# A change to a kernel

A Trainium2 kernel in Tile. Each change is traced through the code before it is run; then its result is given, and at the end why.

## The inputs

From the reference program:

~~~python
kernel_name = 'mk_recurrent_d1_jaxref_r4_cfdb0b'
_drawn_inputs = setup_inputs
def setup_inputs(seed: int=0):
    np.random.seed(seed)
    _w = jnp.asarray
    def _L0_attn_setup():
        import jax, jax.numpy as jnp
        import numpy as np
        B, T, D, H = (4, 512, 256, 16)
        HD = D // H
        def l2_norm(x, eps=1e-12):
            return x / jnp.maximum(jnp.linalg.norm(x, axis=-1, keepdims=True), eps)
        key = jax.random.key(seed)
        ks = jax.random.split(key, 11)
        std = 0.02
        w = lambda k, shape: jax.random.normal(k, shape, jnp.float32) * std
        return dict(x=jax.random.normal(ks[0], (B, T, D), jnp.float32), Wq=w(ks[1], (D, D)), Wk=w(ks[2], (D, D)), Wv=w(ks[3], (D, D)), Wgamma=w(ks[4], (D, H)), Wf1=w(ks[5], (D, HD)), Wf2=w(ks[6], (HD, D)), Wog1=w(ks[7], (D, HD)), Wog2=w(ks[8], (HD, D)), norm_w=jnp.ones((D,), jnp.float32), Wo=w(ks[9], (D, D)))
    _L0_attn_in = _L0_attn_setup()
    def _L0_ffn_setup():
        import jax, jax.numpy as jnp
        import numpy as np
        B, S, D = (2, 512, 256)
        E, K, DFF = (8, 2, 4 * 256)
        EPS_GATE = 1e-08
        EPS_LN = 1e-05
        key = jax.random.key(seed)
        ks = jax.random.split(key, 4)
        scaled = lambda k, shape, fan: jax.random.normal(k, shape, jnp.float32) / np.sqrt(fan).astype(np.float32)
        return {'x': jax.random.normal(ks[0], (B, S, D), jnp.float32), 'Wg': scaled(ks[1], (D, E), D), 'bg': jnp.zeros((E,), jnp.float32), 'W1': scaled(ks[2], (E, D, DFF), D), 'b1': jnp.zeros((E, DFF), jnp.float32), 'W2': scaled(ks[3], (E, DFF, D), DFF), 'b2': jnp.zeros((E, D), jnp.float32), 'gamma': jnp.ones((D,), jnp.float32), 'beta': jnp.zeros((D,), jnp.float32)}
    _L0_ffn_in = _L0_ffn_setup()
    _d = {'L0_attn_x': _L0_attn_in['x'], 'L0_attn_Wq': _L0_attn_in['Wq'], 'L0_attn_Wk': _L0_attn_in['Wk'], 'L0_attn_Wv': _L0_attn_in['Wv'], 'L0_attn_Wgamma': _L0_attn_in['Wgamma'], 'L0_attn_Wf1': _L0_attn_in['Wf1'], 'L0_attn_Wf2': _L0_attn_in['Wf2'], 'L0_attn_Wog1': _L0_attn_in['Wog1'], 'L0_attn_Wog2': _L0_attn_in['Wog2'], 'L0_attn_norm_w': _L0_attn_in['norm_w'], 'L0_attn_Wo': _L0_attn_in['Wo'], 'L0_ffn_Wg': _L0_ffn_in['Wg'], 'L0_ffn_bg': _L0_ffn_in['bg'], 'L0_ffn_W1': _L0_ffn_in['W1'], 'L0_ffn_b1': _L0_ffn_in['b1'], 'L0_ffn_W2': _L0_ffn_in['W2'], 'L0_ffn_b2': _L0_ffn_in['b2'], 'L0_ffn_gamma': _L0_ffn_in['gamma'], 'L0_ffn_beta': _L0_ffn_in['beta']}
    _x0 = _d['L0_attn_x']
    _d['L0_attn_x'] = jax.random.normal(jax.random.fold_in(jax.random.key(seed), 1), (8, 512, 256), dtype=_x0.dtype)
    del _x0
    return _d
def setup_inputs(seed=0):
    import zlib
    import numpy as np
    out = dict(_drawn_inputs(seed))
    spreads = {'L0_attn_norm_w': (1.0, 0.2),
     'L0_ffn_bg': (0.0, 0.1),
     'L0_ffn_b1': (0.0, 0.365),
     'L0_ffn_b2': (0.0, 0.1),
     'L0_ffn_gamma': (1.0, 0.2),
     'L0_ffn_beta': (0.0, 0.404)}
    factors = {'L0_attn_Wgamma': 8.0,
     'L0_attn_Wf1': 8.0,
     'L0_attn_Wf2': 8.0,
     'L0_attn_Wog1': 8.0,
     'L0_attn_Wog2': 8.0}
    for name, (base, spread) in spreads.items():
        noise = np.random.default_rng([zlib.crc32(name.encode()), seed]).standard_normal(out[name].shape)
        drawn = base * np.exp(spread * noise) if base else spread * noise
        out[name] = jnp.asarray(drawn.astype(out[name].dtype))
    for name, factor in factors.items():
        out[name] = (out[name] * factor).astype(out[name].dtype)
    return out
~~~

## The kernel

This version passes the check below.

~~~python
from contextlib import ExitStack
import concourse.bass as bass
import concourse.tile as tile
from concourse import mybir
from concourse.masks import make_identity
from concourse._compat import with_exitstack
F32 = mybir.dt.float32
I32 = mybir.dt.int32
AF = mybir.ActivationFunctionType
ALU = mybir.AluOpType
AX = mybir.AxisListType
PSUM = bass.MemoryType.PSUM
DRAM = bass.MemoryType.DRAM
P = 128
NB = 64
CS = [16, 16, 16, 16, 16, 16, 16, 16]
HB = 4
EARLY = 50.0
PART = 0.75
TS = 256
@with_exitstack
def recurrent_attn_moe_kernel(
    ctx: ExitStack,
    tc: tile.TileContext,
    x: bass.AP,
    Wq: bass.AP,
    Wk: bass.AP,
    Wv: bass.AP,
    Wgamma: bass.AP,
    Wf1: bass.AP,
    Wf2: bass.AP,
    Wog1: bass.AP,
    Wog2: bass.AP,
    norm_w: bass.AP,
    Wo: bass.AP,
    Wg: bass.AP,
    bg: bass.AP,
    W1: bass.AP,
    b1: bass.AP,
    W2: bass.AP,
    b2: bass.AP,
    gamma: bass.AP,
    beta: bass.AP,
    out: bass.AP,
):
    nc = tc.nc
    B, T, D = x.shape
    H = Wgamma.shape[1]
    HD = D // H
    E, _, DFF = W1.shape
    KD = D // P
    NF = DFF // P
    NTB = T // NB
    NP = B * NB // P
    NT = NTB * NP
    HP = P // HD
    SB = HB * HD
    NSB = P // SB
    NX = 2 * NT * P // TS + E - 1
    assert B * H == P and KD == 2 and 2 * NB == P and B * NB == 512 and NP == 4
    assert len(CS) == NTB and NSB <= 4 and 2 * SB <= P
    const = ctx.enter_context(tc.tile_pool(name="const", bufs=1))
    dram = ctx.enter_context(tc.tile_pool(name="dram", bufs=1, space=DRAM))
    ps_c = ctx.enter_context(tc.tile_pool(name="ps_c", bufs=1, space=PSUM))
    ps_p = ctx.enter_context(tc.tile_pool(name="ps_p", bufs=4, space=PSUM))
    def bank(name):
        return ps_p.tile([P, 512], F32, tag="ps", name=name)
    ident = const.tile([P, P], F32, name="ident")
    make_identity(nc, ident)
    eps = const.tile([P, 1], F32, name="eps")
    nc.gpsimd.memset(eps, 1e-5)
    ones = const.tile([P, P], F32, name="ones")
    nc.gpsimd.memset(ones, 1.0)
    upper = const.tile([P, P], F32, name="upper")
    nc.gpsimd.affine_select(
        upper, ones, pattern=[[1, P]], base=0, channel_multiplier=-1,
        compare_op=ALU.is_gt, fill=0.0,
    )
    heads = const.tile([P, HB], F32, name="heads")
    nc.vector.tensor_reduce(
        heads,
        ident.rearrange("p (s h k) -> p h s k", h=HB, k=HD),
        AX.XY,
        ALU.add,
    )
    xs_dram = dram.tile([NX * TS, D], F32, name="xs_dram")
    y_dram = dram.tile([NX * TS, D], F32, name="y_dram")
    kqd_d, g_d, og_d, v_d, fq_d, pc_d, kt_d, ro_d, o_d = ([] for _ in range(9))
    for s, C in enumerate(CS):
        for to, shape, name in (
            (kqd_d, [3, P, HD, NB], "kqd"),
            (g_d, [P, NB], "g"),
            (og_d, [HD, B * NB], "og"),
            (v_d, [B // 2, NB, 2, D], "v"),
            (fq_d, [P, HD, 2 * NB], "fq"),
            (pc_d, [P, HD, NB // C], "pc"),
            (kt_d, [NB, P, HD], "kt"),
            (ro_d, [B // 2, NB // C, 2 * C, 2 * D], "ro"),
            (o_d, [P, NB, HD], "o"),
        ):
            to.append(dram.tile(shape, F32, name=f"{name}_{s}"))
    cw = const.tile([P, NT, E], F32, name="cw")
    share = const.tile([P, 2, NT], F32, name="share")
    slot = const.tile([P, 2, NT], I32, name="slot")
    owner = const.tile([P, NX], I32, name="owner")
    bias = const.tile([P, NX, NF], F32, name="bias")
    wo_sb = const.tile([P, KD, D], F32, name="wo_sb")
    wog2_sb = const.tile([HD, D], F32, name="wog2_sb")
    b2_sb = const.tile([E, D], F32, name="b2_sb")
    gam_sb = const.tile([P, D], F32, name="gam_sb")
    bet_sb = const.tile([P, D], F32, name="bet_sb")
    bg_sb = const.tile([P, E], F32, name="bg_sb")
    sp = ctx.enter_context(tc.tile_pool(name="inner", bufs=2))
    PC = ps_c.tile([P, 4, 4, P], F32, name="PC")
    nc.vector.memset(PC, 0.0)
    def rows_of(ap, s, bb):
        return ap.rearrange("(c bb) t d -> bb t c d", bb=2)[bb, s * NB : (s + 1) * NB]
    prologue = ctx.enter_context(ExitStack())
    tokens = prologue.enter_context(tc.tile_pool(name="tokens", bufs=1, side="right"))
    xn = tokens.tile([P, NT, D], F32, name="xn")
    b1T = tokens.tile([P, E * NF], F32, name="b1T")
    projecting = ExitStack()
    setup = projecting.enter_context(tc.tile_pool(name="setup", bufs=2, side="right"))
    def load_weight(name, w, n):
        t = setup.tile([P, KD, n], F32, name=name, bufs=1)
        nc.sync.dma_start(t, w.rearrange("(j p) n -> p j n", p=P))
        return t
    def load_tokens(s):
        for bb in range(2):
            nc.sync.dma_start(
                xn[bb * NB : (bb + 1) * NB, s * NP : (s + 1) * NP], rows_of(x, s, bb)
            )
    def norm(s):
        xt = xn[:, s * NP : (s + 1) * NP]
        mv = setup.tile([P, NP, 2], F32, name="mv")
        for n in range(NP):
            st = setup.tile([P, 6], F32, name="st", bufs=4)
            nc.vector.bn_stats(st, xt[:, n])
            nc.vector.bn_aggr(mv[:, n], st)
        rstd = setup.tile([P, NP], F32, name="rstd")
        nc.scalar.activation(rstd, mv[:, :, 1], AF.Sqrt, bias=eps)
        nc.vector.reciprocal(rstd, rstd)
        for n in range(NP):
            nc.vector.tensor_scalar(
                xt[:, n], xt[:, n], mv[:, n, 0:1], rstd[:, n : n + 1],
                ALU.subtract, ALU.mult,
            )
    wfg_sb = setup.tile([P, KD, 64 + HD], F32, name="wfg_sb", bufs=1)
    nc.gpsimd.memset(wfg_sb, 0.0)
    load_tokens(0)
    for lo, w in ((0, Wf1), (32, Wgamma), (64, Wog1)):
        nc.sync.dma_start(
            wfg_sb[:, :, lo : lo + HD], w.rearrange("(j p) n -> p j n", p=P)
        )
    wf2_sb = setup.tile([HD, D], F32, name="wf2_sb", bufs=1)
    nc.sync.dma_start(wf2_sb, Wf2)
    wk_sb = load_weight("wk_sb", Wk, D)
    wq_sb = load_weight("wq_sb", Wq, D)
    wg_sb = load_weight("wg_sb", Wg, E)
    load_tokens(1)
    wv_sb = load_weight("wv_sb", Wv, D)
    for s in range(2, NTB):
        load_tokens(s)
    nc.sync.dma_start(bg_sb, bg.partition_broadcast(P))
    b1r = setup.tile([E * NF, P], F32, name="b1r", bufs=1)
    nc.sync.dma_start(b1r, b1.rearrange("e (f p) -> (e f) p", p=P))
    zero = setup.tile([P, 2 * D], F32, name="zero", bufs=1)
    nc.gpsimd.memset(zero, 0.0)
    rows = xs_dram.rearrange("(n p r) d -> p n (r d)", p=P, r=2)
    for i in range(0, NX, 13):
        to = rows[:, i : i + 13]
        nc.sync.dma_start(to, zero.unsqueeze(1).to_broadcast(list(to.shape)))
    pg = bank("pg")
    def transposed(s):
        xT = setup.tile([P, KD, B * NB], F32, name="xT")
        for j in range(KD):
            pt = bank("pt")
            for n in range(NP):
                nc.tensor.transpose(
                    pt[:, n * P : (n + 1) * P], xn[:, s * NP + n, j * P : (j + 1) * P], ident
                )
            nc.scalar.copy(xT[:, j], pt)
        return xT
    def logits(s, xT):
        for n in range(NP):
            for j in range(KD):
                nc.tensor.matmul(
                    pg[:, (s * NP + n) * E : (s * NP + n + 1) * E],
                    xT[:, j, n * P : (n + 1) * P],
                    wg_sb[:, j],
                    start=(j == 0),
                    stop=(j == KD - 1),
                )
    def project(s, xT):
        def project_by(w, lo, hi):
            pp = bank("pp")
            for j in range(KD):
                nc.tensor.matmul(
                    pp[: hi - lo], w[:, j, lo:hi], xT[:, j], start=(j == 0), stop=(j == KD - 1)
                )
            return pp
        def stage():
            return setup.tile([P, B * NB], F32, tag="stage", name="st_p", bufs=4)
        def spread(dst, piece, src):
            rows = dst.rearrange("(b h) k t -> h k b t", h=H)[piece * HP : (piece + 1) * HP]
            nc.sync.dma_start(
                rows.rearrange("h k b t -> (h k) b t"), src.rearrange("p (b t) -> p b t", b=B)
            )
        pfg = project_by(wfg_sb, 0, 64 + HD)
        f1 = setup.tile([HD, B * NB], F32, name="f1", bufs=1)
        nc.scalar.copy(f1, pfg[:HD])
        gs = setup.tile([64 + HD, B * NB], F32, name="gs", bufs=1)
        nc.scalar.activation(gs[32 : 32 + H], pfg[32 : 32 + H], AF.Sigmoid)
        nc.scalar.copy(gs[64:], pfg[64 : 64 + HD])
        nc.sync.dma_start(
            g_d[s].rearrange("(b h) t -> h b t", h=H),
            gs[32 : 32 + H].rearrange("p (b t) -> p b t", b=B),
        )
        nc.sync.dma_start(og_d[s], gs[64:])
        for i in range(KD):
            pd = bank("pd")
            nc.tensor.matmul(pd, wf2_sb[:, i * P : (i + 1) * P], f1, start=True, stop=True)
            st = stage()
            nc.scalar.activation(st, pd, AF.Sigmoid)
            spread(kqd_d[s][2], i, st)
        for n, w in ((0, wk_sb), (1, wq_sb)):
            for i in range(KD):
                pp = project_by(w, i * P, (i + 1) * P)
                st = stage()
                nc.scalar.activation(st, pp, AF.Silu)
                spread(kqd_d[s][n], i, st)
        for n in range(0, NP, 2):
            pv = bank("pv")
            for k in range(2):
                for j in range(KD):
                    nc.tensor.matmul(
                        pv[:, k * D : (k + 1) * D],
                        xT[:, j, (n + k) * P : (n + k + 1) * P],
                        wv_sb[:, j],
                        start=(j == 0),
                        stop=(j == KD - 1),
                    )
            st = stage()
            nc.scalar.copy(st, pv)
            for bb in range(2):
                nc.scalar.dma_start(
                    v_d[s][n : n + 2, :, bb].rearrange("c t d -> t c d"),
                    st[bb * NB : (bb + 1) * NB].rearrange("p (c d) -> p c d", c=2),
                )
    for s in range(NTB):
        norm(s)
        xT = transposed(s)
        logits(s, xT)
        if s == 0:
            project(s, xT)
            pb = bank("pb")
            nc.tensor.transpose(pb[:, : E * NF], b1r, ident[: E * NF, : E * NF])
            nc.vector.tensor_copy(b1T, pb[:, : E * NF])
    def route(gp, wide, hot1, hot2, both):
        shape = [P, NT, E]
        sums = [both]
        step = 1
        while step < NT:
            t = gp.tile(shape, F32, tag="sums", name="sums", bufs=2)
            nc.vector.tensor_copy(t[:, :step], sums[-1][:, :step])
            nc.vector.tensor_tensor(
                t[:, step:], sums[-1][:, step:], sums[-1][:, : NT - step], ALU.add
            )
            sums.append(t)
            step *= 2
        upto = sums[-1]
        before = gp.tile(shape, F32, name="before")
        nc.vector.tensor_tensor(before, upto, both, ALU.subtract)
        pr = ps_p.tile([P, 512], F32, tag="ps", name="pr")
        flat = "p n e -> p (n e)"
        nc.tensor.matmul(pr[:, : NT * E], ones, before.rearrange(flat), start=True, stop=False)
        nc.tensor.matmul(pr[:, : NT * E], upper, both.rearrange(flat), start=False, stop=True)
        pn = ps_p.tile([P, 512], F32, tag="ps", name="pn")
        nc.tensor.matmul(pn[:, :E], ones, upto[:, NT - 1], start=True, stop=True)
        full = gp.tile([P, E], F32, name="full")
        whole = gp.tile([P, E], I32, name="whole")
        nc.vector.tensor_scalar_add(full, pn[:, :E], float(TS - 1))
        nc.vector.tensor_copy(whole, full)
        bits = TS.bit_length() - 1
        nc.vector.tensor_scalar(
            whole, whole, bits, bits, ALU.arith_shift_right, ALU.logical_shift_left
        )
        nc.vector.tensor_copy(full, whole)
        end = full
        step = 1
        while step < E:
            t = gp.tile([P, E], F32, tag="end", name="end", bufs=2)
            nc.vector.tensor_copy(t[:, :step], end[:, :step])
            nc.vector.tensor_tensor(t[:, step:], end[:, step:], end[:, : E - step], ALU.add)
            end = t
            step *= 2
        base = gp.tile([P, E], F32, name="base")
        nc.vector.tensor_tensor(base, end, full, ALU.subtract)
        row = gp.tile(shape, F32, name="row")
        nc.vector.tensor_tensor(
            row,
            pr[:, : NT * E].rearrange("p (n e) -> p n e", e=E),
            base.unsqueeze(1).to_broadcast(shape),
            ALU.add,
        )
        rowf = gp.tile([P, 2, NT], F32, name="rowf")
        for i, hot in enumerate((hot1, hot2)):
            at = gp.tile(shape, F32, tag="sums", name="at", bufs=2)
            nc.vector.tensor_tensor(at, hot, row, ALU.mult)
            nc.vector.tensor_reduce(rowf[:, i], at, AX.X, ALU.add)
        nc.vector.tensor_copy(slot, rowf)
        first = gp.tile([P, NX], I32, name="first")
        nc.gpsimd.iota(first, [[TS, NX]], base=0, channel_multiplier=0)
        firstf = gp.tile([P, NX], F32, name="firstf")
        nc.vector.tensor_copy(firstf, first)
        tiles = [P, NX, E]
        past = gp.tile(tiles, F32, name="past")
        nc.vector.tensor_tensor(
            past,
            firstf.unsqueeze(2).to_broadcast(tiles),
            end.unsqueeze(1).to_broadcast(tiles),
            ALU.is_ge,
        )
        which = gp.tile([P, NX], F32, name="which")
        nc.vector.tensor_reduce(which, past, AX.X, ALU.add)
        nc.vector.tensor_scalar_min(which, which, float(E - 1))
        nc.vector.tensor_copy(owner, which)
        number = gp.tile([P, E], I32, name="number")
        nc.gpsimd.iota(number, [[1, E]], base=0, channel_multiplier=0)
        numberf = gp.tile([P, E], F32, name="numberf")
        nc.vector.tensor_copy(numberf, number)
        nc.vector.tensor_tensor(
            past,
            which.unsqueeze(2).to_broadcast(tiles),
            numberf.unsqueeze(1).to_broadcast(tiles),
            ALU.is_equal,
        )
        pick = [P, NX, NF, E]
        picked = gp.tile(pick, F32, name="picked")
        nc.vector.tensor_tensor(
            picked,
            past.unsqueeze(2).to_broadcast(pick),
            b1T.rearrange("p (e f) -> p f e", e=E).unsqueeze(1).to_broadcast(pick),
            ALU.mult,
        )
        nc.vector.tensor_reduce(bias, picked, AX.X, ALU.add)
    def gate(gp, pg):
        if True:
            shape = [P, NT, E]
            def wide(t):
                return t.unsqueeze(2).to_broadcast(shape)
            rank = gp.tile([P, E], F32, name="rank")
            for e in range(E):
                nc.gpsimd.memset(rank[:, e : e + 1], float(E - e))
            lg = gp.tile(shape, F32, name="lg")
            nc.vector.tensor_tensor(
                lg,
                pg[:, : NT * E].rearrange("p (n e) -> p n e", e=E),
                bg_sb.unsqueeze(1).to_broadcast(shape),
                ALU.add,
            )
            m = gp.tile([P, NT], F32, name="m")
            nc.vector.tensor_reduce(m, lg, AX.X, ALU.max)
            nc.vector.tensor_tensor(lg, lg, wide(m), ALU.subtract)
            w = gp.tile(shape, F32, name="w")
            nc.scalar.activation(w, lg, AF.Exp)
            tot = gp.tile([P, NT], F32, name="tot")
            nc.vector.tensor_reduce(tot, w, AX.X, ALU.add)
            nc.vector.reciprocal(tot, tot)
            nc.vector.tensor_tensor(w, w, wide(tot), ALU.mult)
            def first_of_largest(v, name):
                top = gp.tile([P, NT], F32, name=f"top{name}")
                nc.vector.tensor_reduce(top, v, AX.X, ALU.max)
                hot = gp.tile(shape, F32, name=f"hot{name}")
                nc.vector.tensor_tensor(hot, v, wide(top), ALU.is_equal)
                nc.vector.tensor_tensor(
                    hot, hot, rank.unsqueeze(1).to_broadcast(shape), ALU.mult
                )
                first = gp.tile([P, NT], F32, name=f"first{name}")
                nc.vector.tensor_reduce(first, hot, AX.X, ALU.max)
                nc.vector.tensor_tensor(hot, hot, wide(first), ALU.is_equal)
                return top, hot
            top1, hot1 = first_of_largest(w, "1")
            rest = gp.tile(shape, F32, name="rest")
            nc.vector.scalar_tensor_tensor(rest, hot1, -2.0, w, ALU.mult, ALU.add)
            top2, hot2 = first_of_largest(rest, "2")
            nc.vector.tensor_tensor(cw, hot1, hot2, ALU.add)
            route(gp, wide, hot1, hot2, cw)
            den = gp.tile([P, NT], F32, name="den")
            nc.vector.tensor_tensor(den, top1, top2, ALU.add)
            nc.vector.tensor_scalar_add(den, den, 1e-8)
            nc.vector.reciprocal(den, den)
            nc.vector.tensor_tensor(share[:, 0], top1, den, ALU.mult)
            nc.vector.tensor_tensor(share[:, 1], top2, den, ALU.mult)
            nc.vector.tensor_tensor(cw, cw, w, ALU.mult)
            nc.vector.tensor_tensor(cw, cw, wide(den), ALU.mult)
    def scatter():
        for n in range(NT):
            for i in range(2):
                ins = nc.gpsimd.indirect_dma_start(
                    out=xs_dram[:, :],
                    out_offset=bass.IndirectOffsetOnAxis(ap=slot[:, i, n : n + 1], axis=0),
                    in_=xn[:, n],
                    in_offset=None,
                )
                tc.declare_no_dep(
                    ins.ins, group="scatter", reason="no two tokens have the same row"
                )
                tc.add_to_no_dep_group("scatter", ins.ins)
    def op(size):
        return 0.1 + size / 960
    def fetch(s):
        raw = sp.tile([P, 3, HD, NB], F32, tag="raw", name="raw", bufs=1)
        nc.sync.dma_start(
            raw.rearrange("p n k t -> p n (k t)"), kqd_d[s].rearrange("n p k t -> p n (k t)")
        )
        g = sp.tile([P, NB], F32, name="g")
        nc.sync.dma_start(g, g_d[s])
        made[s] = raw, g
    def turn_keys(s):
        raw, g = made[s]
        X = sp.tile([P, 3, NB, HD], F32, name="X", bufs=1)
        for m in range(3):
            nc.scalar.copy(X[:, m], raw[:, m].rearrange("p k t -> p t k"))
        made[s] = X, g
    def scratch(shape, tag="scratch", room=32 * NB):
        t = sp.tile([P, room], F32, tag=tag, name=tag, bufs=1)
        size = 1
        for m in shape:
            size *= m
        axes = "abcd"[: len(shape)]
        return t[:, :size].rearrange(
            f"p ({' '.join(axes)}) -> p {' '.join(axes)}", **dict(zip(axes, shape))
        )
    def prepare(s):
        C = CS[s]
        n = NB // C
        X, g = made[s]
        k, d = X[:, 0], X[:, 2]
        sq = scratch([NB, HD])
        nc.vector.tensor_tensor(sq, k, k, ALU.mult)
        rn = sp.tile([P, NB], F32, name="rn")
        nc.vector.tensor_reduce(rn, sq, AX.X, ALU.add)
        nc.vector.tensor_scalar_max(rn, rn, 1e-24)
        nc.scalar.activation(rn, rn, AF.Sqrt)
        dc = d.rearrange("p (c i) k -> p c i k", i=C)
        dec = sp.tile([P, n, C, HD], F32, name="dec", bufs=1)
        nc.vector.tensor_copy(dec[:, :, 0], dc[:, :, 0])
        for i in range(1, C):
            nc.vector.tensor_tensor(dec[:, :, i], dec[:, :, i - 1], dc[:, :, i], ALU.mult)
        pcs = sp.tile([P, HD, n], F32, name="pcs")
        nc.vector.tensor_copy(pcs.rearrange("p k c -> p c k"), dec[:, :, C - 1])
        nc.vector.reciprocal(rn, rn)
        yield 2 * op(NB * HD) + C * op(n * HD)
        nc.vector.tensor_tensor(
            k, k, rn.unsqueeze(2).to_broadcast([P, NB, HD]), ALU.mult
        )
        made[s] = X, g, dec, pcs
        yield op(NB * HD)
    def fine(s):
        C = CS[s]
        n = NB // C
        W = C + HD
        X, g, dec, pcs = made[s]
        k, d = X[:, 0], X[:, 2]
        Z = sp.tile([P, n, C, W], F32, name="Z")
        nc.vector.tensor_copy(Z.rearrange("p c j w -> p (c j) w")[:, :, C:], k)
        nc.vector.tensor_tensor(
            k, k, g.unsqueeze(2).to_broadcast([P, NB, HD]), ALU.mult
        )
        nc.vector.scalar_tensor_tensor(k, k, -1.0, d, ALU.mult, ALU.mult)
        yield 3 * op(NB * HD)
        fq = sp.tile([P, HD, n, 2, C], F32, tag="raw", name="fq", bufs=1)
        def decayed(m):
            aq = scratch([NB, HD], "scratch_o", NB * HD)
            nc.vector.tensor_tensor(
                aq, X[:, m], dec.rearrange("p c i k -> p (c i) k"), ALU.mult
            )
            nc.scalar.copy(
                fq[:, :, :, m].rearrange("p k c i -> p c i k"),
                aq.rearrange("p (c i) k -> p c i k", i=C),
            )
        A = sp.tile([P, n, C, C], F32, name="A", bufs=1)
        FA = sp.tile([P, 2 * B, n, 2 * C], F32, name="FA")
        PcF = sp.tile([P, 2 * B, n], F32, name="PcF")
        step = X.rearrange("p n (c i) k -> p n i c k", i=C)
        for i in range(C):
            if i == 0:
                decayed(0)
            if i == C // 4:
                decayed(1)
                nc.sync.dma_start(pc_d[s], pcs)
            if i == C // 2:
                nc.sync.dma_start(fq_d[s], fq.rearrange("p k c a i -> p k (c a i)"))
            if i == C - 2:
                nc.sync.dma_start(
                    FA.rearrange("p g c i -> p g (c i)"),
                    fq_d[s].rearrange("(g h) k x -> (h k) g x", h=HP),
                )
                nc.sync.dma_start(PcF, pc_d[s].rearrange("(g h) k c -> (h k) g c", h=HP))
            if i == C - 1 and s + 1 < NTB:
                fetch(s + 1)
            if i:
                nc.vector.tensor_tensor(
                    Z[:, :, :i, C:],
                    Z[:, :, :i, C:],
                    step[:, 2, i].unsqueeze(2).to_broadcast([P, n, i, HD]),
                    ALU.mult,
                )
                pr = scratch([n, i, HD])
                nc.vector.tensor_tensor(
                    pr,
                    Z[:, :, :i, C:],
                    step[:, 0, i].unsqueeze(2).to_broadcast([P, n, i, HD]),
                    ALU.mult,
                )
                nc.vector.tensor_reduce(A[:, :, i, :i], pr, AX.X, ALU.add)
            pr = scratch([n, i + 1, HD])
            nc.vector.tensor_tensor(
                pr,
                Z[:, :, : i + 1, C:],
                step[:, 1, i].unsqueeze(2).to_broadcast([P, n, i + 1, HD]),
                ALU.mult,
            )
            nc.vector.tensor_reduce(Z[:, :, : i + 1, i], pr, AX.X, ALU.add)
            yield 5 * op(n * (i + 1) * HD)
        for l in range(C - 1, 0, -1):
            if l == C // 2 and s + 1 < NTB:
                turn_keys(s + 1)
            w = W - l
            pr = scratch([n, l, w])
            nc.vector.tensor_tensor(
                pr,
                Z[:, :, l, l:].unsqueeze(2).to_broadcast([P, n, l, w]),
                A[:, :, l, :l].unsqueeze(3).to_broadcast([P, n, l, w]),
                ALU.mult,
            )
            nc.vector.tensor_tensor(Z[:, :, :l, l:], Z[:, :, :l, l:], pr, ALU.add)
            yield 2 * op(n * l * w)
        nc.sync.dma_start(
            kt_d[s].rearrange("t p k -> p t k"), Z.rearrange("p c j w -> p (c j) w")[:, :, C:]
        )
        made[s] = FA, PcF, Z
        yield 0.0
        load_chunks(s, 0)
    def fine_cost(s):
        C = CS[s]
        n = NB // C
        return (
            8 * op(NB * HD)
            + C * op(n * HD)
            + sum(5 * op(n * (i + 1) * HD) for i in range(C))
            + sum(2 * op(n * l * (C + HD - l)) for l in range(1, C))
        )
    made = {}
    GC = 4
    vz, cp, pending = [], [], []
    now = {}
    def open_chain(pool):
        cp.append(pool)
        now["loads"] = 0
        for i in range(2):
            t = pool.tile([P, GC, 2 * D], F32, name=f"vz{i}", bufs=1)
            nc.gpsimd.memset(t, 0.0)
            vz.append(t)
    def begin_chain():
        S = cp[0].tile([P, 4, 4, SB], F32, name="S")
        nc.vector.memset(S, 0.0)
        now["S"] = S
    def load_chunks(s, c):
        C = CS[s]
        VZ = vz[now["loads"] % 2]
        now["loads"] += 1
        KT = cp[0].tile([P, GC, 2 * D], F32, name="KT")
        for q in range(4):
            lo, at = 32 * q, slice(c * C, (c + GC) * C)
            nc.sync.dma_start(
                VZ[lo : lo + C], v_d[s][q, at].rearrange("(c i) b d -> i c (b d)", i=C)
            )
            nc.sync.dma_start(
                KT[lo : lo + C],
                kt_d[s][at, 32 * q : 32 * q + 32].rearrange("(c i) p k -> i c (p k)", i=C),
            )
        now[s, c // GC] = VZ, KT
    p1 = PC[:, :NSB, :, P // 2 : P // 2 + SB]
    p4 = PC[:, :, :, :SB]
    flat = "p q m v -> p (q m) v"
    def by_state(s, c):
        C = CS[s]
        FA, PcF, _ = made[s]
        S = now["S"]
        for m in range(4):
            for q in range(4):
                for b in range(NSB):
                    lo = b * SB
                    nc.tensor.matmul(
                        p1[32 * q : 32 * q + 2 * C, b, m],
                        FA[lo : lo + SB, 4 * q + m, c],
                        S[lo : lo + SB, q, m],
                        start=True,
                        stop=True,
                    )
        if not last(s, c):
            dec = cp[0].tile([P, 4, 4, SB], F32, name="sdec", bufs=1)
            nc.gpsimd.tensor_tensor(
                dec.rearrange(flat),
                S.rearrange(flat),
                PcF[:, :, c].unsqueeze(2).to_broadcast([P, 16, SB]),
                ALU.mult,
            )
            now["dec"] = dec
        store_chunks()
    def store_chunks():
        for store in pending:
            store()
        pending.clear()
    def last(s, c):
        return s == NTB - 1 and c == NB // CS[s] - 1
    def add_v(s, c):
        C = CS[s]
        if c % 2 == 0:
            now["RO"] = cp[0].tile([P, 2, 2 * D], F32, name="RO")
        RO = now["RO"]
        ro = RO[:, c % 2]
        shape = "p (m b v) -> p m b v"
        nc.vector.tensor_tensor(
            ro.rearrange(shape, m=4, v=SB),
            p1.rearrange("p b m v -> p m b v"),
            now[s, c // GC][0][:, c % GC].rearrange(shape, m=4, v=SB),
            ALU.add,
        )
        now["ro"] = ro
        def store():
            for q in range(4):
                nc.sync.dma_start(
                    ro_d[s][q, c - 1 : c + 1].rearrange("c r d -> r c d"),
                    RO[32 * q : 32 * q + 2 * C],
                )
        if c % 2 == 1:
            pending.append(store)
    def by_keys(s, c):
        C = CS[s]
        KT, ro = now[s, c // GC][1], now["ro"]
        for m in range(4):
            for q in range(4):
                for b in range(NSB):
                    lo = m * P + b * SB
                    nc.tensor.matmul(
                        p4[b * SB : (b + 1) * SB, q, m],
                        KT[32 * q : 32 * q + C, c % GC, lo : lo + SB],
                        ro[32 * q : 32 * q + C, lo : lo + SB],
                        start=True,
                        stop=True,
                    )
    def renew():
        S = cp[0].tile([P, 4, 4, SB], F32, name="S")
        for h in range(HB):
            at = slice(h * HD, (h + 1) * HD)
            nc.vector.scalar_tensor_tensor(
                S.rearrange(flat)[:, :, at],
                p4.rearrange(flat)[:, :, at],
                heads[:, h : h + 1],
                now["dec"].rearrange(flat)[:, :, at],
                ALU.mult,
                ALU.add,
            )
        now["S"] = S
    def load_output(s):
        C = CS[s]
        n = NB // C
        ro = cp[0].tile([P, n, 2 * C, HD], F32, name="ro", bufs=1)
        for q in range(4):
            nc.sync.dma_start(
                ro[32 * q : 32 * q + 32].rearrange("p c r v -> p (c r) v"),
                ro_d[s][q].rearrange("c r (p v) -> p (c r) v", v=HD),
            )
        now["out", s] = ro
    def output(s):
        C = CS[s]
        n = NB // C
        Z = made[s][2]
        ro = now["out", s]
        for j in range(C):
            shape = [P, n, C - j, HD]
            pr = scratch([n, C - j, HD], "scratch_o", NB * HD)
            nc.vector.tensor_tensor(
                pr,
                Z[:, :, j, j:C].unsqueeze(3).to_broadcast(shape),
                ro[:, :, j].unsqueeze(2).to_broadcast(shape),
                ALU.mult,
            )
            o = ro[:, :, C + j :]
            nc.vector.tensor_tensor(o, o, pr, ALU.add)
            yield 2 * op(n * (C - j) * HD)
        nc.sync.dma_start(
            o_d[s].rearrange("p (c i) v -> p c (i v)", i=C),
            ro[:, :, C:].rearrange("p c i v -> p c (i v)"),
        )
        written.append(s)
    def output_cost(s):
        C = CS[s]
        return sum(2 * op(NB // C * i * HD) for i in range(1, C + 1))
    written = []
    def experts(mp):
        def load_weights(t):
            e = nc.sync.value_load(owner[0:1, t : t + 1], min_val=0, max_val=E - 1)
            w1 = mp.tile([P, KD, DFF], F32, name="w1")
            nc.sync.dma_start(w1, W1[bass.ds(e, 1)].rearrange("o (j p) f -> p (o j) f", p=P))
            w2 = mp.tile([P, NF, D], F32, name="w2")
            nc.sync.dma_start(w2, W2[bass.ds(e, 1)].rearrange("o (f p) d -> p (o f) d", p=P))
            return w1, w2
        def load_rows(t):
            xs = mp.tile([P, TS // P, D], F32, name="xs")
            nc.sync.dma_start(
                xs, xs_dram[t * TS : (t + 1) * TS].rearrange("(n p) d -> p n d", p=P)
            )
            return xs
        def turn(xs):
            pt = bank("pt").rearrange("p (j t) -> p j t", j=KD)
            for j in range(KD):
                for n in range(TS // P):
                    nc.tensor.transpose(
                        pt[:, j, n * P : (n + 1) * P], xs[:, n, j * P : (j + 1) * P], ident
                    )
            xT = mp.tile([P, KD, TS], F32, name="xT_s")
            nc.scalar.copy(xT, pt)
            return xT
        def store(t, y):
            nc.sync.dma_start(
                y_dram[t * TS : (t + 1) * TS].rearrange("(n p) d -> p n d", p=P), y
            )
        xs, nxt, y = load_rows(0), load_rows(1), None
        w1, w2 = load_weights(0)
        xT = turn(xs)
        yield 0.9
        for t in range(NX):
            hs = []
            for f in range(0, NF, 2):
                ph = bank("ph").rearrange("p (k t) -> p k t", k=2)
                h = mp.tile([P, 2, TS], F32, name="h", bufs=6)
                hs.append(h)
                for k in range(2):
                    for j in range(KD):
                        nc.tensor.matmul(
                            ph[:, k],
                            w1[:, j, (f + k) * P : (f + k + 1) * P],
                            xT[:, j],
                            start=(j == 0),
                            stop=(j == KD - 1),
                        )
                    nc.scalar.activation(
                        h[:, k], ph[:, k], AF.Gelu, bias=bias[:, t, f + k : f + k + 1]
                    )
                if f == 0:
                    if y is not None:
                        store(t - 1, y)
                    xs, nxt = nxt, load_rows(t + 2) if t + 2 < NX else None
                    ahead = load_weights(t + 1) if t + 1 < NX else (None, None)
                yield 1.9
            if t + 1 < NX:
                xT = turn(xs)
                yield 0.9
            py = bank("py").rearrange("p (n d) -> p n d", d=D)
            for n in range(TS // P):
                for f in range(NF):
                    nc.tensor.matmul(
                        py[:, n],
                        hs[f // 2][:, f % 2, n * P : (n + 1) * P],
                        w2[:, f],
                        start=(f == 0),
                        stop=(f == NF - 1),
                    )
                if n == 0:
                    yield 3.9
            y = mp.tile([P, TS // P, D], F32, name="y", bufs=1)
            nc.scalar.copy(y, py)
            w1, w2 = ahead
            yield 3.9
        store(NX - 1, y)
    experts_cost = NX * (4 * 1.9 + 0.9 + 2 * 3.9)
    def combine(fp, gates):
        def gather(n):
            ys = []
            for k in range(2):
                y = fp.tile([P, D], F32, name=f"y{k}")
                nc.gpsimd.indirect_dma_start(
                    out=y,
                    out_offset=None,
                    in_=y_dram[:, :],
                    in_offset=bass.IndirectOffsetOnAxis(ap=slot[:, k, n : n + 1], axis=0),
                )
                ys.append(y)
            return ys
        def second_bias(n):
            pc = bank("pc")
            nc.tensor.transpose(pc[:E, :P], cw[:, n, :], ident)
            cwT = fp.tile([E, P], F32, name="cwT")
            nc.scalar.copy(cwT, pc[:E, :P])
            pb2 = bank("pb2")
            nc.tensor.matmul(pb2[:, :D], cwT, b2_sb, start=True, stop=True)
            return pb2
        ahead = gather(0), second_bias(0)
        yield 1.0
        for n in range(NT):
            s, i = divmod(n, NP)
            (ys, pb2), ahead = ahead, None
            if n + 1 < NT:
                ahead = gather(n + 1), second_bias(n + 1)
            if i == 0:
                g = fp.tile([P, NP, D], F32, name=f"gate{s}", bufs=1)
                mv = fp.tile([P, NP, 2], F32, name="mv_g")
            nc.vector.scalar_tensor_tensor(
                g[:, i], ys[0], share[:, 0, n : n + 1], pb2[:, :D], ALU.mult, ALU.add
            )
            nc.vector.scalar_tensor_tensor(
                g[:, i], ys[1], share[:, 1, n : n + 1], g[:, i], ALU.mult, ALU.add
            )
            st = fp.tile([P, 6], F32, name="st_g", bufs=4)
            nc.vector.bn_stats(st, g[:, i])
            nc.vector.bn_aggr(mv[:, i], st)
            yield 2.0
            if i < NP - 1:
                continue
            rstd = fp.tile([P, NP], F32, name="rstd_g")
            nc.scalar.activation(rstd, mv[:, :, 1], AF.Sqrt, bias=eps)
            yield 0.5
            nc.vector.reciprocal(rstd, rstd)
            for k in range(NP):
                nc.vector.tensor_scalar(
                    g[:, k], g[:, k], mv[:, k, 0:1], rstd[:, k : k + 1], ALU.subtract, ALU.mult
                )
            wide = [P, NP, D]
            nc.vector.tensor_tensor(g, g, gam_sb.unsqueeze(1).to_broadcast(wide), ALU.mult)
            nc.vector.tensor_tensor(g, g, bet_sb.unsqueeze(1).to_broadcast(wide), ALU.add)
            nc.scalar.activation(g, g, AF.Silu)
            gates[s] = g
            yield 4.0
    def finish(fp, gates, s):
        xt = fp.tile([P, NP, D], F32, name="xt_f", bufs=1)
        for bb in range(2):
            nc.sync.dma_start(xt[bb * NB : (bb + 1) * NB], rows_of(x, s, bb))
        og1 = fp.tile([HD, B * NB], F32, name="og1", bufs=1)
        nc.sync.dma_start(og1, og_d[s])
        o = fp.tile([P, NP, H, HD], F32, name="o_f")
        for b in range(B):
            lo = (b % 2) * NB
            nc.sync.dma_start(
                o[lo : lo + NB, b // 2], o_d[s][b * H : (b + 1) * H].rearrange("h t v -> t h v")
            )
        o = o.rearrange("p n h v -> p n (h v)")
        g = gates[s]
        yield 1.0
        sgs = []
        for i in range(0, NP, 2):
            p2 = bank("p2").rearrange("p (n d) -> p n d", n=2)
            for k in range(2):
                nc.tensor.matmul(
                    p2[:, k], og1[:, (i + k) * P : (i + k + 1) * P], wog2_sb, start=True, stop=True
                )
            sg = fp.tile([P, 2, D], F32, tag="half", name="sg", bufs=3)
            nc.scalar.activation(sg, p2, AF.Sigmoid)
            sgs.append(sg)
        yield 1.5
        mv = fp.tile([P, NP, 2], F32, name="mv_f")
        for i in range(NP):
            if i % 2 == 0:
                nc.vector.tensor_tensor(o[:, i : i + 2], o[:, i : i + 2], sgs[i // 2], ALU.mult)
            st = fp.tile([P, 6], F32, name="st_f", bufs=4)
            nc.vector.bn_stats(st, o[:, i])
            nc.vector.bn_aggr(mv[:, i], st)
        rstd = fp.tile([P, NP], F32, name="rstd_f")
        nc.scalar.activation(rstd, mv[:, :, 1], AF.Sqrt, bias=eps)
        yield 3.0
        nc.vector.reciprocal(rstd, rstd)
        for i in range(NP):
            nc.vector.tensor_scalar(
                o[:, i], o[:, i], mv[:, i, 0:1], rstd[:, i : i + 1], ALU.subtract, ALU.mult
            )
        yield 1.5
        zTs = []
        for i in range(0, NP, 2):
            pz = bank("pz").rearrange("p (n j t) -> p n j t", n=2, j=KD)
            for k in range(2):
                for j in range(KD):
                    nc.tensor.transpose(pz[:, k, j], o[:, i + k, j * P : (j + 1) * P], ident)
            zT = fp.tile([P, 2, KD, P], F32, tag="half", name="zT", bufs=3)
            nc.scalar.copy(zT, pz)
            zTs.append(zT)
        yield 2.0
        for i in range(0, NP, 2):
            po = bank("po").rearrange("p (n d) -> p n d", n=2)
            for k in range(2):
                for j in range(KD):
                    nc.tensor.matmul(
                        po[:, k], zTs[i // 2][:, k, j], wo_sb[:, j],
                        start=(j == 0), stop=(j == KD - 1),
                    )
            nc.vector.tensor_tensor(g[:, i : i + 2], po, g[:, i : i + 2], ALU.mult)
        yield 2.0
        nc.vector.tensor_tensor(xt, xt, g, ALU.add)
        for bb in range(2):
            nc.sync.dma_start(rows_of(out, s, bb), xt[bb * NB : (bb + 1) * NB])
    with tc.tile_pool(name="gate", bufs=1) as gp:
        gate(gp, pg)
    scatter()
    for s in range(1, NTB):
        project(s, transposed(s))
    nc.sync.dma_start(wog2_sb, Wog2)
    nc.sync.dma_start(b2_sb, b2)
    nc.sync.dma_start(gam_sb, gamma.partition_broadcast(P))
    nc.sync.dma_start(bet_sb, beta.partition_broadcast(P))
    nc.sync.dma_start(wo_sb, Wo.rearrange("(j p) n -> p j n", p=P))
    nw_sb = setup.tile([P, KD], F32, name="nw_sb", bufs=1)
    for j in range(KD):
        nc.sync.dma_start(nw_sb[:, j : j + 1], norm_w[j * P : (j + 1) * P].unsqueeze(1))
    for j in range(KD):
        nc.vector.tensor_scalar_mul(wo_sb[:, j], wo_sb[:, j], nw_sb[:, j : j + 1])
    projecting.close()
    prologue.close()
    WAIT = "nothing to do yet"
    class Work:
        def __init__(self):
            self.queue = []
            self.credit = 0.0
        def spend(self, share):
            self.credit += share
            while self.queue and self.credit > 0:
                cost = next(self.queue[0], None)
                if cost is None:
                    self.queue.pop(0)
                elif cost is WAIT:
                    self.credit = 0.0
                else:
                    self.credit -= cost
            if not self.queue:
                self.credit = 0.0
    late = ExitStack()
    gates = {}
    def everything_else():
        with tc.tile_pool(name="moe", bufs=2, side="right") as mp:
            yield from experts(mp)
        fp = late.enter_context(tc.tile_pool(name="fin", bufs=2, side="right"))
        yield from combine(fp, gates)
        for s in range(NTB):
            while s not in written:
                yield WAIT
            yield from finish(fp, gates, s)
    inner, beside = Work(), Work()
    beside.queue.append(everything_else())
    with tc.manual_schedule():
        fetch(0)
        turn_keys(0)
        inner.queue += [prepare(0), fine(0)]
        open_chain(ctx.enter_context(tc.tile_pool(name="chain", bufs=2)))
        cost = fine_cost(0)
        for _ in range(16):
            inner.spend(cost / 16)
            beside.spend(EARLY / 16)
        while inner.queue:
            inner.spend(1.0)
        begin_chain()
        per_chunk = (experts_cost - EARLY) / (PART * sum(NB // C for C in CS))
        for s, C in enumerate(CS):
            n = NB // C
            cost = 0.0
            if s + 1 < NTB:
                inner.queue += [prepare(s + 1)]
                cost += fine_cost(s + 1)
            if s:
                inner.queue += [output(s - 1)]
                cost += output_cost(s - 1)
            if s + 1 < NTB:
                inner.queue += [fine(s + 1)]
            for c in range(n):
                by_state(s, c)
                if c == 0 and s:
                    load_output(s - 1)
                if c % GC == 1 and c + GC - 1 < n:
                    load_chunks(s, c + GC - 1)
                inner.spend(0.3 * cost / n)
                add_v(s, c)
                beside.spend(0.5 * per_chunk)
                inner.spend(0.5 * cost / n)
                if not last(s, c):
                    by_keys(s, c)
                    renew()
                if c == n - 1:
                    store_chunks()
                beside.spend(0.5 * per_chunk)
                inner.spend(0.2 * cost / n)
            while inner.queue:
                inner.spend(1.0)
        load_output(NTB - 1)
        inner.queue.append(output(NTB - 1))
        while inner.queue or beside.queue:
            inner.spend(3.0)
            beside.spend(3.0)
    late.close()
_INS = [
    'L0_attn_x', 'L0_attn_Wq', 'L0_attn_Wk', 'L0_attn_Wv', 'L0_attn_Wgamma', 'L0_attn_Wf1',
    'L0_attn_Wf2', 'L0_attn_Wog1', 'L0_attn_Wog2', 'L0_attn_norm_w', 'L0_attn_Wo', 'L0_ffn_Wg',
    'L0_ffn_bg', 'L0_ffn_W1', 'L0_ffn_b1', 'L0_ffn_W2', 'L0_ffn_b2', 'L0_ffn_gamma', 'L0_ffn_beta',
]
_OUTS = [((8, 512, 256), 'float32')]
def kernel(**inputs):
    import numpy as _np
    import concourse.bacc as _bacc
    import concourse.tile as _tile
    from concourse import mybir as _mybir
    from concourse.bass_utils import run_bass_kernel_spmd as _run
    nc = _bacc.Bacc("TRN2", target_bir_lowering=False, num_devices=1)
    arrays, args = {}, []
    for name in _INS:
        a = _np.ascontiguousarray(inputs[name])
        arrays[f"in_{name}_dram"] = a
        args.append(nc.dram_tensor(f"in_{name}_dram", a.shape, _mybir.dt.from_np(a.dtype), kind="ExternalInput").ap())
    for i, (shape, dtype) in enumerate(_OUTS):
        dt = _mybir.dt.from_np(_np.dtype(dtype))
        args.append(nc.dram_tensor(f"out_{i}_dram", shape, dt, kind="ExternalOutput").ap())
    with _tile.TileContext(nc) as tc:
        recurrent_attn_moe_kernel(tc, *args)
    r = _run(nc, [arrays], core_ids=[0])
    got = tuple(r.results[0][f"out_{i}_dram"] for i in range(len(_OUTS)))
    return got[0]
~~~

## The check

Each version is built for the chip and then run in the instruction-level simulator with its race detector on. The run must end, and the outputs must be finite and agree with the reference within bounds. A version can fail by a data race, a semaphore race, a deadlock, NaN or inf, wrong values, a read of memory that it has not written, or a refusal by the build. The simulator fills memory that was never written with NaN and refuses most reads of bytes that still belong to an earlier tile. Tile gives a tile its slot at its first write; tiles of one tag take their slots in the order in which the code first writes them, while other ready work may be reordered; a deadlock over slots is found when the kernel is built. The race detector takes semaphore waits and drains, with what follows from them, as order. Queue order serves between TensorE's matmuls and transposes, except in the row-tile case below; on another engine it does not order a compute instruction's write after an earlier compute instruction's read, whatever the distance. It also counts as data races, when nothing orders them, two engines on one PSUM bank and 32-partition quadrant, reads included; two matmuls from different row tiles of one tiling mode into one bank and quadrant; and two Pool instructions in which different Q7 cores both read or both write the same 16 partitions, the cores being counted from each operand's start partition. A wait on an engine's compute instruction covers its earlier compute instructions. Most reads of SBUF or PSUM bytes last written under another tensor's name are refused, padding included.

## Change 1, to the kernel above

~~~diff
--- before.py
+++ after.py
@@ -200,16 +200,16 @@
                 )
             return pp
         def stage():
-            return setup.tile([P, B * NB], F32, tag="stage", name="st_p", bufs=4)
+            return setup.tile([P, B * NB], F32, tag="stage", name="st_p", bufs=3)
         def spread(dst, piece, src):
             rows = dst.rearrange("(b h) k t -> h k b t", h=H)[piece * HP : (piece + 1) * HP]
             nc.sync.dma_start(
                 rows.rearrange("h k b t -> (h k) b t"), src.rearrange("p (b t) -> p b t", b=B)
             )
         pfg = project_by(wfg_sb, 0, 64 + HD)
-        f1 = setup.tile([HD, B * NB], F32, name="f1", bufs=1)
+        gs = setup.tile([64 + HD, B * NB], F32, name="gs", bufs=1)
+        f1 = gs[:HD]
         nc.scalar.copy(f1, pfg[:HD])
-        gs = setup.tile([64 + HD, B * NB], F32, name="gs", bufs=1)
         nc.scalar.activation(gs[32 : 32 + H], pfg[32 : 32 + H], AF.Sigmoid)
         nc.scalar.copy(gs[64:], pfg[64 : 64 + HD])
         nc.sync.dma_start(
@@ -223,12 +223,14 @@
             st = stage()
             nc.scalar.activation(st, pd, AF.Sigmoid)
             spread(kqd_d[s][2], i, st)
+        yield 3.5
         for n, w in ((0, wk_sb), (1, wq_sb)):
             for i in range(KD):
                 pp = project_by(w, i * P, (i + 1) * P)
                 st = stage()
                 nc.scalar.activation(st, pp, AF.Silu)
                 spread(kqd_d[s][n], i, st)
+                yield 1.8
         for n in range(0, NP, 2):
             pv = bank("pv")
             for k in range(2):
@@ -247,12 +249,14 @@
                     v_d[s][n : n + 2, :, bb].rearrange("c t d -> t c d"),
                     st[bb * NB : (bb + 1) * NB].rearrange("p (c d) -> p c d", c=2),
                 )
+            yield 1.8
     for s in range(NTB):
         norm(s)
         xT = transposed(s)
         logits(s, xT)
         if s == 0:
-            project(s, xT)
+            for _ in project(s, xT):
+                pass
             pb = bank("pb")
             nc.tensor.transpose(pb[:, : E * NF], b1r, ident[: E * NF, : E * NF])
             nc.vector.tensor_copy(b1T, pb[:, : E * NF])
@@ -903,8 +907,6 @@
     with tc.tile_pool(name="gate", bufs=1) as gp:
         gate(gp, pg)
     scatter()
-    for s in range(1, NTB):
-        project(s, transposed(s))
     nc.sync.dma_start(wog2_sb, Wog2)
     nc.sync.dma_start(b2_sb, b2)
     nc.sync.dma_start(gam_sb, gamma.partition_broadcast(P))
@@ -915,8 +917,6 @@
         nc.sync.dma_start(nw_sb[:, j : j + 1], norm_w[j * P : (j + 1) * P].unsqueeze(1))
     for j in range(KD):
         nc.vector.tensor_scalar_mul(wo_sb[:, j], wo_sb[:, j], nw_sb[:, j : j + 1])
-    projecting.close()
-    prologue.close()
     WAIT = "nothing to do yet"
     class Work:
         def __init__(self):
@@ -934,9 +934,19 @@
                     self.credit -= cost
             if not self.queue:
                 self.credit = 0.0
+    def both(share, other):
+        for _ in range(8):
+            inner.spend(share / 8)
+            beside.spend(other / 8)
     late = ExitStack()
     gates = {}
     def everything_else():
+        for s in range(1, NTB):
+            xT = transposed(s)
+            yield 1.0
+            yield from project(s, xT)
+        projecting.close()
+        prologue.close()
         with tc.tile_pool(name="moe", bufs=2, side="right") as mp:
             yield from experts(mp)
         fp = late.enter_context(tc.tile_pool(name="fin", bufs=2, side="right"))
@@ -953,13 +963,12 @@
         inner.queue += [prepare(0), fine(0)]
         open_chain(ctx.enter_context(tc.tile_pool(name="chain", bufs=2)))
         cost = fine_cost(0)
-        for _ in range(16):
-            inner.spend(cost / 16)
-            beside.spend(EARLY / 16)
+        for _ in range(4):
+            both(cost / 4, EARLY / 4)
         while inner.queue:
             inner.spend(1.0)
         begin_chain()
-        per_chunk = (experts_cost - EARLY) / (PART * sum(NB // C for C in CS))
+        per_chunk = (7 * 15.3 + experts_cost - EARLY) / (PART * sum(NB // C for C in CS))
         for s, C in enumerate(CS):
             n = NB // C
             cost = 0.0
@@ -971,26 +980,28 @@
                 cost += output_cost(s - 1)
             if s + 1 < NTB:
                 inner.queue += [fine(s + 1)]
+            cost /= n
             for c in range(n):
                 by_state(s, c)
-                if c == 0 and s:
-                    load_output(s - 1)
                 if c % GC == 1 and c + GC - 1 < n:
                     load_chunks(s, c + GC - 1)
-                inner.spend(0.3 * cost / n)
+                inner.spend(0.3 * cost)
                 add_v(s, c)
-                beside.spend(0.5 * per_chunk)
-                inner.spend(0.5 * cost / n)
+                both(0.25 * cost, 0.5 * per_chunk)
                 if not last(s, c):
                     by_keys(s, c)
+                    inner.spend(0.25 * cost)
                     renew()
                 if c == n - 1:
                     store_chunks()
-                beside.spend(0.5 * per_chunk)
-                inner.spend(0.2 * cost / n)
+                both(0.1 * cost, 0.25 * per_chunk)
+                if c == n - 1:
+                    while s and s - 1 not in written:
+                        inner.spend(1.0)
+                    load_output(s)
+                both(0.1 * cost, 0.25 * per_chunk)
             while inner.queue:
                 inner.spend(1.0)
-        load_output(NTB - 1)
         inner.queue.append(output(NTB - 1))
         while inner.queue or beside.queue:
             inner.spend(3.0)
~~~

### Trace

1. The diff, hunk by hunk.
- Hunk 1: tag "stage" goes from 4 slots to 3. `f1` becomes the view `gs[:HD]`, and its own tile is removed.
- Hunks 2 and 3: `project` gets yields of 3.5, 4 × 1.8 and 2 × 1.8, so it becomes a generator. `project(0, xT)` is drained in place.
- Hunks 4 and 5: the loop `project(s, transposed(s))` for s = 1..7 and the two `close()` calls leave the prologue.
- Hunk 6: `both()` is added. The projections and the closes move to the head of `everything_else`. Pools `setup` and `tokens` now live alongside `chain` and the tiles of `inner`.
- Hunk 7: the first spending loop is rewritten, and the numerator of `per_chunk` grows by 7 × 15.3.
- Hunk 8: spending is split differently. `load_output(s)` moves to c == n − 1 of its own block, after `s - 1` is written. The final `load_output` is removed.

2. `f1 = gs[:HD]`. ScalarE writes partitions 0–15, 32–47 and 64–79 of `gs`. The matmul reads partitions 0–15 as the moving operand, with `wf2_sb` also starting at partition 0. The two DMAs read 32–47 and 64–79. Every byte read is written first under the name `gs`. With bufs=1 the next `gs` waits for the matmuls and DMAs of the previous one, all traced earlier. With three slots of "stage", each tile is read only by its own DMAs directly after its write, so no cycle forms.

3. Is each projection traced before its reader? Each costs 1.0 + 3.5 + 7.2 + 3.6 = 15.3. `fetch(1)` is traced at i = 15 of `fine(0)`, reading `kqd_d[1]` and `g_d[1]`.
- op(1024) = 1.167. `fine_cost(0)` = 9.33 + 2.67 + (8 + 0.333 × 136 = 53.3) + (3 + 8 × 2600/960 = 24.7) = 90.0.
- Before step i = 15, `inner` has spent 5 + 1.17 + 3.5 + (7.5 + 40) = 57.2, about 64 % of the 32 small rounds.
- `beside` has then received about 31, and `kqd_d[1]` is complete after 11.7.
- By the end of the opening phase 50 is spent, so projections 1–3 (45.9) are traced.
- `experts_cost` = 39 × 16.3 = 635.7, and `per_chunk` = (107.1 + 635.7 − 50)/24 = 28.9, or 115 per block. The remaining 57 are traced within chunks 0–1 of block 0.
- `fetch(2)` in `fine(1)` finds projection 2 already traced, and `v_d[s]` precedes `load_chunks(s, 0)` likewise.

4. `load_output(s)` at c = 3. `add_v(s, 1)` queues a store that `by_state(s, 2)` flushes. The store of `add_v(s, 3)` is flushed by `store_chunks()` at c == n − 1, just before the load. All four chunks of `ro_d[s]` are therefore written. `ro` has bufs=1, and `while s and s - 1 not in written` traces all of `output(s - 1)`, its DMA to `o_d` included, before the new `ro` is written. The queue is prepare, output, fine, so the loop ends. For s = 7 the load comes before `output(7)` is queued. `Z` has 2 slots: `Z(s+1)` takes the slot of `Z(s-1)`, which `output(s - 1)` finishes with ahead of `fine(s + 1)` in the queue.

5. PSUM. `PC` holds 4 banks and tag "ps" has 4. `pg` is last read in `gate`, before the moved projections. During them only `beside` takes "ps" banks, each evacuated by ScalarE straight after its matmuls. `PC` lies in other banks, so VectorE's reads of `p1` and `p4` do not meet them.

6. Does SBUF hold `tokens`, `setup`, `inner` and `chain` together? `open_chain` now enters `chain` while both right-side pools are open. Bytes per partition, each tile rounded to 32:
- const: ident, ones, upper 1536; eps, heads, bg_sb 96; cw 1024; share, slot 512; owner 160; bias 39 × 8 × 4 = 1248; wo_sb 2048; wog2, b2, gam, bet 4096. Sum 10720.
- inner: raw 12288; g 512; X 12288; scratch 8192; scratch_o 4096; rn 512; dec 4096; pcs 512; Z 2 × 8192; A 4096; FA 2 × 8192; PcF 2 × 256. Sum 79872.
- chain: vz 16384; S 2 × 4096; KT 2 × 8192; sdec 4096; RO 2 × 4096; ro 8192. Sum 61440.
- tokens: xn 32768; b1T 256. Sum 33024.
- setup: wk, wq, wv 6144; wg 64; mv, st, rstd 256; wfg 640; wf2 1024; b1r 512; zero 2048; xT 8192; stage 6144; gs 2048; nw_sb 32. Sum 27104.
- Total: 10720 + 79872 + 61440 + 33024 + 27104 = 212160.

7. The limit. The Trainium skill, "SBUF — State Buffer", gives 224 KiB active per partition less 16 KiB of descriptor scratch, about 208 KiB, which is 212992 bytes. The total of step 6 is 832 bytes below it. Without the two savings of hunk 1 it would be 4096 higher and over. The figure is approximate, so the margin is thin, but on the printed sizes it fits.

8. The other phases. The pool `gate` opens earlier, beside const, `tokens`, `setup` and `inner`, and without `chain`. It holds `picked` at 9984, about nine 1 KiB tiles and small ones, some 25 KiB, well below the 61440 of `chain`. Pool `moe` holds w1 and w2 32768, xs 4096, xT_s 4096, h 12288 and y 2048, sum 55296, less than the 60128 freed by the two closes. It opens only after them.

9. Pool order. `setup` and `tokens` close in reverse order on the right side, and `moe` opens on the right afterwards. `chain` is on the left and is untouched. `moe` reuses bytes of `xn` and `setup`, whose last readers (the scatter DMAs, the transposes of `transposed(7)`, the stage DMAs) are all traced before the close, and Tile's releases depend on every accessor. The exit stack `prologue` is entered in `ctx`; a second close at exit finds it empty.

10. Neighbours under the manual schedule. The projections now sit between `fine` and chain instructions in trace order. TensorE: full-array transposes and matmuls write "ps" banks, distinct from `PC`. The K = 16 `wf2` matmuls each own a bank. ScalarE: Sigmoid and Silu interleave with Sqrt and copies, a matter of table loads that the build places. SP: a `spread` DMA waits on its activation, traced earlier. Every wait for data or a slot points backward in trace order, so none of these makes a queue block on later work. `xT` has 2 slots, and each is fully consumed before the next but one is written.

11. End of run. `everything_else` reaches `combine` after about 743 units, near block 6. `finish(s)` waits on `written`. The last loop drains both queues, since `output(7)` appends 7.

12. Weighing. No read precedes its writer and no slot cycle was found. The riskiest new accesses are the load into the single-slot `ro`, closed by `while s and s - 1 not in written`, and `fetch(1)`, closed by the credit count of step 3. The remaining danger is a refusal for space, with a margin of 832 bytes against an approximate limit. The forecast is a pass.

Verdict before the run: it passes the check (chance of passing: 62 in 100).

### Result

The version passed the check.

## Why change 1 passed

A near version deadlocked:

~~~text
DeadlockException: Deadlock detected!
Tile ro_9948 (needed by I-9949, InstDMACopy from kernel.py::677) is waiting for a slot of tag 'ro' (without tag= or offset=, a tile's tag is its name) of pool 'chain' (bufs=1); all of that tag's slots are held by ro_9231.
If the tiles on a line above must be live at the same time, raise bufs= for their tag or give some of them another tag.
  line 1029, in kernel: with _tile.TileContext(nc) as tc:
~~~

From that version to this one:

~~~diff
--- before.py
+++ after.py
@@ -16,5 +16,5 @@
 CS = [16, 16, 16, 16, 16, 16, 16, 16]
 HB = 4
-EARLY = 60.0
+EARLY = 50.0
 PART = 0.75
 TS = 256
@@ -997,4 +997,6 @@
                 both(0.1 * cost, 0.25 * per_chunk)
                 if c == n - 1:
+                    while s and s - 1 not in written:
+                        inner.spend(1.0)
                     load_output(s)
                 both(0.1 * cost, 0.25 * per_chunk)
~~~

The weak place is the move of `load_output(s)` to `c == n - 1`. Tag `ro` of pool `chain` has bufs=1, so the new tile needs the slot that `output(s - 1)` holds until its DMA into `o_d`. The rule comes from the code and the message: under `tc.manual_schedule()` the load must be traced after the last reader of the old `ro`.

For s = 1 to 6 the queue (prepare 6.2, output 21.3, then fine) finishes `output(s - 1)` early in a block budget of 90 or more. For s = 7 only `output(6)` is queued, and `cost` is 21.33 / 4 = 5.33 per chunk. The last chunk skips `inner.spend(0.25 * cost)`, so 3 × 5.33 + 0.65 × 5.33 = 19.5 is spent when the load is reached. Steps j = 13 to 15 and the `o_d` store are still untraced.

`while s and s - 1 not in written: inner.spend(1.0)` traces them first. The near version lacks this loop. It also has `EARLY = 60.0`, which paces only `beside` and leaves the order of `output` and `load_output` unchanged. Its message shows `ro_9948`, needed by DMA `I-9949`, waiting for the only slot, held by `ro_9231`. These are likely the tiles of blocks 7 and 6; the message names no block. Without the loop, the store that frees the slot is traced after the blocked load, and both are issued on `nc.sync`. The build found this, so no program resulted.

On a chip. No chip run of this version is shown, and a pass in the simulator leaves that open.

The trace in hindsight. Step 4 decided it by naming the `written` loop, though it did not show that only s = 7 needs the loop.

One small error and one loose phrase:
- Step 8, "some 25 KiB": pool `gate` recounts to 9984 + 9216 + 1248 + 1888 = 22336 bytes.
- Step 10, "full-array transposes and matmuls": `pfg` is written on only 80 partitions, but its matmuls contract over all 128 rows into a bank of their own, so the step's conclusion stands.

The credit counts of step 3 and the total of 212160 bytes recount correctly. The pass settles the space doubt of step 7; its overflow without the two savings is not run. Step 6 assumed 32-byte rounding. Step 9 rested on unprinted builder behaviour for the side of `chain` and for closing pools inside the manual schedule.

To carry over. When a load into a bufs=1 tag moves earlier in a manually scheduled, credit-paced trace, check for every block that the previous tile's last reader is traced before it. Count the last block separately, since its budget and skipped branches differ.
